# A change to a kernel

A Trainium2 kernel in Tile for eight cores. Each change is traced through the code before it is run; then its result is given, and at the end why.

## The inputs

From the reference program:

~~~python
kernel_name = 'mk_flamingo_gated_d2_seqx_r4_bcbec6'
~~~

The reference program's inputs, by name, type and shape, before any split over the cores:

~~~text
x: bfloat16 [4, 512, 512]
ctx_2048: bfloat16 [4, 512, 512]
g_xattn: bfloat16 [2]
g_ffn: bfloat16 [2]
L0_xattn_w: bfloat16 [512]
L0_xattn_u: bfloat16 [512]
L0_ffn_w1: bfloat16 [2048, 512]
L0_ffn_w2: bfloat16 [2048, 512]
L0_ffn_w3: bfloat16 [512, 2048]
L1_xattn_wq: bfloat16 [512, 512]
L1_xattn_bq: bfloat16 [512]
L1_xattn_wkv: bfloat16 [1024, 512]
L1_xattn_bkv: bfloat16 [1024]
L1_xattn_wp: bfloat16 [512, 512]
L1_xattn_bp: bfloat16 [512]
L1_ffn_gamma: bfloat16 [512]
L1_ffn_W: bfloat16 [512, 512]
~~~

## The kernel

This version passes the check below.

~~~python
import numpy as np
import concourse.bass as bass
import concourse.tile as tile
from concourse import mybir
from concourse.masks import make_identity
F32 = mybir.dt.float32
BF = mybir.dt.bfloat16
I8 = mybir.dt.int8
AF = mybir.ActivationFunctionType
ALU = mybir.AluOpType
AX = mybir.AxisListType
ALLC = ("core_a", "core_b", "hbm")
GROUPS = [list(range(8))]
MAGIC = 12582912.0
P = 128
N1 = 1536 + 8
N2 = 2048 + 8
N3 = 768 + 8
def input_shard_spec():
    return {
        "x": (("core_a", "core_b"), None, None),
        "ctx_2048": (("core_a", "core_b"), None, None),
        "L0_ffn_w1": (ALLC, None),
        "L0_ffn_w2": (ALLC, None),
        "L0_ffn_w3": (None, ALLC),
        "L1_xattn_wq": (ALLC, None),
        "L1_xattn_wkv": (ALLC, None),
        "L1_xattn_wp": (ALLC, None),
        "L1_ffn_W": (ALLC, None),
    }
def kernel(tc, ins, outs):
    nc = tc.nc
    out = outs[0]
    V, S, G, T = nc.vector, nc.scalar, nc.gpsimd, nc.tensor
    with (
        tc.sbuf_pool(name="const", bufs=1) as cp,
        tc.sbuf_pool(name="work", bufs=1) as wp_,
        tc.tile_pool(name="psum", bufs=1, space=bass.MemoryType.PSUM) as pp,
    ):
        _body(nc, tc, ins, out, V, S, G, T, cp, wp_, pp)
def _body(nc, tc, ins, out, V, S, G, T, cp, wk, pp):
    def ct(shape, dt, name, tag=None):
        return cp.tile(shape, dt, name=name, tag=tag or name)
    def wt(shape, dt, name, bufs=2):
        return wk.tile(shape, dt, name=name, tag=name, bufs=bufs)
    def ps_mm(dt=F32, shape=(P, 512)):
        return pp.tile(list(shape), dt, name="mm", tag="mm", bufs=4)
    def ps_tr(dt=BF, shape=(P, 1024)):
        return pp.tile(list(shape), dt, name="tr", tag="tr", bufs=2)
    def ps_acc(dt=F32, shape=(P, 512)):
        return pp.tile(list(shape), dt, name="acc", tag="acc", bufs=1)
    def ps_pv(dt=F32, shape=(P, 512)):
        return pp.tile(list(shape), dt, name="pv", tag="pv", bufs=1)
    ins = {k: (v[:] if len(v.shape) == 1 else v[:, :] if len(v.shape) == 2 else v[:, :, :]) for k, v in ins.items()}
    S.preload_act_table_set("natural_log_exp_and_others")
    pid = nc.sync.partition_id()
    h = pid % 2
    x_d, c_d = ins["x"][0], ins["ctx_2048"][0]
    w1s = ct([P, 2, 512], BF, "w1s")
    w2s = ct([P, 2, 512], BF, "w2s")
    w3s = ct([P, 4, 256], BF, "w3s")
    wkvs = ct([P, 512], BF, "wkvs")
    qps = ct([P, 512], BF, "qps")
    Ws = ct([64, 512], BF, "Ws")
    xt = ct([P, 4, 512], BF, "xt")
    cx = ct([P, 4, 512], BF, "cx")
    gs = ct([P, 4], BF, "gs")
    sv = ct([16, P], BF, "sv")
    bv1 = ct([1, 512], BF, "bv1")
    bp_bc = ct([P, 512], BF, "bp_bc")
    gam = ct([P, 512], BF, "gam")
    nc.sync.dma_start(out=xt[:, 2:4, :], in_=x_d[bass.ds(256 - h * 256, 256), :].rearrange("(j p) c -> p j c", p=P))
    nc.sync.dma_start(out=xt[:, 0:2, :], in_=x_d[bass.ds(h * 256, 256), :].rearrange("(j p) c -> p j c", p=P))
    nc.scalar.dma_start(out=wkvs[:], in_=ins["L1_xattn_wkv"])
    nc.scalar.dma_start(out=w1s[:], in_=ins["L0_ffn_w1"].rearrange("(j p) c -> p j c", p=P))
    nc.scalar.dma_start(out=sv[0:4, :], in_=ins["L0_xattn_w"].rearrange("(j p) -> j p", p=P))
    nc.scalar.dma_start(out=sv[4:8, :], in_=ins["L0_xattn_u"].rearrange("(j p) -> j p", p=P))
    nc.scalar.dma_start(out=sv[8:12, :], in_=ins["L1_xattn_bq"].rearrange("(j p) -> j p", p=P))
    nc.scalar.dma_start(out=sv[12:16, :], in_=ins["L1_xattn_bkv"][0:512].rearrange("(j p) -> j p", p=P))
    nc.sync.dma_start(out=w2s[:], in_=ins["L0_ffn_w2"].rearrange("(j p) c -> p j c", p=P))
    nc.sync.dma_start(out=cx[:, 2:4, :], in_=c_d[bass.ds(256 - h * 256, 256), :].rearrange("(j p) c -> p j c", p=P))
    nc.sync.dma_start(out=cx[:, 0:2, :], in_=c_d[bass.ds(h * 256, 256), :].rearrange("(j p) c -> p j c", p=P))
    nc.sync.dma_start(out=qps[0:64, :], in_=ins["L1_xattn_wq"])
    nc.sync.dma_start(out=qps[64:128, :], in_=ins["L1_xattn_wp"])
    nc.sync.dma_start(out=w3s[:], in_=ins["L0_ffn_w3"].rearrange("(j p) c -> p j c", p=P))
    nc.sync.dma_start(out=Ws[:], in_=ins["L1_ffn_W"])
    nc.sync.dma_start(out=gs[:, 0:2], in_=ins["g_xattn"].partition_broadcast(P))
    nc.sync.dma_start(out=gs[:, 2:4], in_=ins["g_ffn"].partition_broadcast(P))
    nc.sync.dma_start(out=bv1[:], in_=ins["L1_xattn_bkv"][512:1024].unsqueeze(0))
    nc.sync.dma_start(out=bp_bc[:], in_=ins["L1_xattn_bp"].partition_broadcast(P))
    nc.sync.dma_start(out=gam[:], in_=ins["L1_ffn_gamma"].partition_broadcast(P))
    ident = ct([P, P], BF, "ident")
    make_identity(nc, ident[:])
    hm = ct([P, 8], F32, "hm")
    V.memset(hm[:], 0.0)
    for r in (1, 3, 5, 7):
        V.memset(hm[:, r:r + 1], 1.0)
    hsel = ct([P, 2], F32, "hsel")
    pv = nc.vector.partition_id()
    V.tensor_copy(hsel[:, 0:1], hm[:, bass.ds(pv, 1)])
    V.tensor_scalar(hsel[:, 1:2], hsel[:, 0:1], 1.0, 1.0e38, op0=ALU.subtract, op1=ALU.mult)
    ones32 = ct([P, P], F32, "ones32")
    V.memset(ones32[:], 1.0)
    onesb = ct([1, P], BF, "onesb")
    V.memset(onesb[:], 1.0)
    iot = ct([P, 256], F32, "iot")
    G.iota(iot[:], pattern=[[-1, 256]], base=255, channel_multiplier=0, allow_small_or_imprecise_dtypes=True)
    Vaug = ct([P, 4, 16, 33], BF, "Vaug")
    G.memset(Vaug[:, :, :, 32:33], 1.0)
    send1 = ct([P, N1], BF, "send1")
    send2 = ct([P, N2], BF, "send2")
    send3 = ct([P, N3], BF, "send3")
    E1 = ct([P, 8, N1], BF, "E1")
    E2_ = ct([P, 8, N2], BF, "E2_")
    E3 = ct([P, 8, N3], BF, "E3")
    junk = ct([P, 1024], BF, "junk")
    junk2 = ct([P, 256], BF, "junk2")
    sums = ct([P, 4], F32, "sums")
    V.memset(sums[:], 0.0)
    V.memset(send1[:, 1536:N1], 0.0)
    V.memset(send2[:, 2048:N2], 0.0)
    V.memset(send3[:, 768:N3], 0.0)
    mhalf = ct([P, 1], F32, "mhalf")
    V.memset(mhalf[:], -0.5)
    def rsqrt(outp, inp, eps):
        v = wt([P, 1], F32, "rsv", 4)
        V.tensor_scalar(v[:], inp, eps, None, op0=ALU.add)
        G.tensor_tensor(outp, v[:], mhalf[:], op=ALU.pow)
    def stats(src, name):
        st = wt([P, 6], F32, name + "st")
        mv = wt([P, 2], F32, name + "mv")
        V.bn_stats(st[:], src)
        V.bn_aggr(mv[:], st[:])
        return mv
    def pack_sums(dst, sums):
        d = dst.rearrange("p (n two) -> p n two", two=2)
        V.tensor_copy(d[:, :, 0], sums)
        V.tensor_tensor(d[:, :, 1], sums, d[:, :, 0], op=ALU.subtract)
    kn = ct([P, 4, 512], BF, "kn")
    kT = ct([P, 2, 4, 256], BF, "kT")
    cT = ct([P, 4, 2, 256], BF, "cT")
    O = ct([P, 4, 257], F32, "O")
    Pst = ct([P, 4, 257], F32, "Pst")
    Qst = ct([P, 4, 257], F32, "Qst")
    car = ct([P, 4, 4], F32, "car")
    oc, noc, pc, qc = (car[:, i, :] for i in range(4))
    ex = ct([P, 4, 256], F32, "ex")
    iw = ct([P, 4, 256], F32, "iw")
    sc = ct([P, 16], F32, "sc")
    w32, u32 = sc[:, 0:4], sc[:, 4:8]
    bqs = ct([P, 4], F32, "bqs")
    yT = ct([P, 4, 256], BF, "yT")
    KT = ct([P, 4, 512], BF, "KT", "kn")
    tg = ct([P, 4], F32, "tg")
    qm = ct([P, 2], F32, "qm")
    qi = ct([P, 512], I8, "qi")
    qpq = ct([P, 512], BF, "qpq")
    def early_ps():
        return pp.tile([P, 1024], BF, name="mm", tag="mm", bufs=4)
    def flip_weight(src, n):
        tp = early_ps()
        for kc in range(4):
            for j in range(n):
                T.transpose(tp[:, (kc * n + j) * 128:(kc * n + j + 1) * 128], src(j, kc), ident[:])
        return tp
    def abs_sum(src, n, rows=P):
        w = src.shape[1]
        S.activation(junk[0:rows, 0:w], src, AF.Abs, accum_out=sums[0:rows, n:n + 1])
    def ln_apply(i, mv, rs):
        V.tensor_scalar(kn[:, i, :], xt[:, i, :], mv[:, 0:1], rs[:], op0=ALU.subtract, op1=ALU.mult)
    def flip_tokens(src, hf):
        tp = early_ps()
        for j in range(4):
            for t in range(2):
                T.transpose(tp[:, j * 256 + t * 128: j * 256 + t * 128 + 128], src[:, hf * 2 + t, j * 128:(j + 1) * 128], ident[:])
        return tp[:].rearrange("p (j t) -> p j t", j=4)
    order = tc.manual_schedule(engines={mybir.EngineType.PE, mybir.EngineType.Activation, mybir.EngineType.DVE, mybir.EngineType.Pool})
    order.__enter__()
    cc_block = tc.collective(replica_groups=GROUPS, shared_outs=[E1[:], E2_[:], E3[:]], sems=3)
    cc = cc_block.__enter__()
    sem1, sem2, sem3 = cc.sems
    mvs = {}
    for i in (2, 3, 0, 1):
        mv = wt([P, 2], F32, "l1mv", 4)
        st = wt([P, 6], F32, "l1st", 4)
        V.bn_stats(st[:], xt[:, i, :])
        V.bn_aggr(mv[:], st[:])
        rs = wt([P, 1], F32, "l1rs", 4)
        rsqrt(rs[:], mv[:, 1:2], 1e-5)
        mvs[i] = (mv, rs)
        if i == 0:
            for k in (2, 3):
                ln_apply(k, *mvs[k])
    tw_ = flip_weight(lambda j, kc: wkvs[:, kc * 128:(kc + 1) * 128], 1)
    S.copy(send1[:, 0:512], tw_[:, 0:512])
    tw_ = flip_weight(lambda j, kc: w1s[:, j, kc * 128:(kc + 1) * 128], 2)
    S.activation(send1[:, 512:1536], tw_[:], AF.Sign)
    abs_sum(w1s[:].rearrange("p j c -> p (j c)"), 0)
    abs_sum(w2s[:].rearrange("p j c -> p (j c)"), 1)
    inc1 = cc.remote_dma_broadcast_einops(E1[:], send1[:], remote_sem=sem1, repeat="R p f -> S p R f")
    sp = ps_tr()
    T.transpose(sp[:, 0:16], sv[:], ident[0:16, 0:16])
    for k in (0, 1):
        ln_apply(k, *mvs[k])
    V.tensor_copy(sc[:], sp[:, 0:16])
    for j in range(4):
        V.tensor_scalar(iw[:, j, :], iot[:], w32[:, j:j + 1], None, op0=ALU.mult)
    ko = flip_tokens(kn, 1)
    S.copy(kT[:, 1], ko)
    abs_sum(w3s[:].rearrange("p j c -> p (j c)"), 2)
    kw = flip_tokens(kn, 0)
    S.copy(kT[:, 0], kw)
    tw2 = flip_weight(lambda j, kc: w2s[:, j, kc * 128:(kc + 1) * 128], 2)
    for j in range(4):
        V.tensor_tensor_reduce(ex[:, j, :], iw[:, j, :], kT[:, 1, j, :], scale=1.0, scalar=-3.0e38, op0=ALU.add, op1=ALU.max, accum_out=oc[:, j:j + 1])
    V.tensor_scalar(O[:, :, 0], oc, hsel[:, 0:1], hsel[:, 1:2], op0=ALU.mult, op1=ALU.add)
    V.tensor_scalar(noc, oc, -1.0, None, op0=ALU.mult)
    S.activation(send2[:, 0:1024], tw2[:], AF.Sign)
    co = flip_tokens(cx, 1)
    tw3 = early_ps()
    for b in range(2):
        for j in range(4):
            T.transpose(tw3[:, b * 512 + j * 128: b * 512 + j * 128 + 128], w3s[:, j, b * 128:(b + 1) * 128], ident[:])
    cw = flip_tokens(cx, 0)
    for j in range(4):
        V.tensor_tensor_scan(O[:, j, 1:257], w32[:, j:j + 1].to_broadcast([P, 256]), kT[:, 0, j, :], O[:, j, 0:1], op0=ALU.add, op1=ALU.max)
    exb = [wt([P, 256], BF, "exb", 4) for j in range(4)]
    for j in range(4):
        S.activation(exb[j][:], ex[:, j, :], AF.Exp, bias=noc[:, j:j + 1], accum_out=qc[:, j:j + 1])
    S.copy(cT[:, :, 1, :], co)
    S.activation(send2[:, 1024:2048], tw3[:], AF.Sign)
    A2 = ct([P, 4, 256], F32, "A2")
    E2, Rd = ex, iw
    E2b = ct([P, 4, 256], BF, "E2b")
    Rb = ct([P, 4, 256], BF, "Rb")
    On, Op = O[:, :, 1:257], O[:, :, 0:256]
    for j in range(4):
        G.tensor_tensor(A2[:, j, :], Op[:, j, :], On[:, j, :], op=ALU.subtract)
        G.tensor_tensor(Rd[:, j, :], kT[:, 0, j, :], Op[:, j, :], op=ALU.subtract)
    pack_sums(send2[:, 2048:2054], sums[:, 0:3])
    cc.wait_inc(sem1, inc1, acquire=[E1[:]])
    inc2 = cc.remote_dma_broadcast_einops(E2_[:], send2[:], remote_sem=sem2, repeat="R p f -> S p R f")
    for j in range(4):
        V.tensor_tensor(E2[:, j, :], kT[:, 0, j, :], On[:, j, :], op=ALU.subtract)
    for j in range(4):
        V.tensor_tensor_reduce(junk2[:], exb[j][:], cT[:, j, 1, :], scale=1.0, scalar=0.0, op0=ALU.mult, op1=ALU.add, accum_out=pc[:, j:j + 1])
    V.tensor_scalar(Pst[:, :, 0], pc, hsel[:, 0:1], None, op0=ALU.mult)
    V.tensor_scalar(Qst[:, :, 0], qc, hsel[:, 0:1], None, op0=ALU.mult)
    nu, de = {}, {}
    def s1(j):
        S.activation(E2b[:, j, :], E2[:, j, :], AF.Exp)
        S.activation(A2[:, j, :], A2[:, j, :], AF.Exp, bias=w32[:, j:j + 1])
        V.tensor_scalar(Rd[:, j, :], Rd[:, j, :], u32[:, j:j + 1], 40.0, op0=ALU.add, op1=ALU.min)
        S.activation(Rb[:, j, :], Rd[:, j, :], AF.Exp)
    def s2(j):
        vO = cT[:, j, 0, :]
        Ev = wt([P, 256], BF, "Ev")
        Rv = wt([P, 256], BF, "Rv")
        nu[j] = wt([P, 256], F32, "nu", 3)
        de[j] = wt([P, 256], F32, "de", 3)
        V.tensor_tensor_scan(Qst[:, j, 1:257], A2[:, j, :], E2b[:, j, :], Qst[:, j, 0:1], op0=ALU.mult, op1=ALU.add)
        G.tensor_tensor(de[j][:], Rb[:, j, :], Qst[:, j, 0:256], op=ALU.add)
        V.tensor_tensor(Ev[:], E2b[:, j, :], vO, op=ALU.mult)
        V.tensor_tensor(Rv[:], Rb[:, j, :], vO, op=ALU.mult)
        V.tensor_tensor_scan(Pst[:, j, 1:257], A2[:, j, :], Ev[:], Pst[:, j, 0:1], op0=ALU.mult, op1=ALU.add)
        (V if j == 3 else G).tensor_tensor(nu[j][:], Rv[:], Pst[:, j, 0:256], op=ALU.add)
        S.activation(de[j][:], de[j][:], AF.Ln)
        S.activation(de[j][:], de[j][:], AF.Exp, scale=-1.0)
    def s3(j):
        V.tensor_tensor(yT[:, j, :], nu[j][:], de[j][:], op=ALU.mult)
    wkvT = E1[:, :, 0:512].rearrange("p r (k o) -> p r k o", k=4)
    w1T = E1[:, :, 512:1536].rearrange("p r (k o) -> p r k o", k=4)
    w2T = E2_[:, :, 0:1024].rearrange("p r (k o) -> p r k o", k=4)
    w3T = E2_[:, :, 1024:2048].rearrange("p r (b o) -> p r b o", b=2)
    qpT = E3[:, :, 0:512].rearrange("p r (k o) -> p r k o", k=4)
    WT = E3[:, :, 512:768]
    s1(0)
    S.copy(cT[:, :, 0, :], cw)
    pks = []
    for g in range(4):
        pk = ps_mm()
        for kc in range(4):
            T.matmul(pk[:], lhsT=wkvT[:, g, kc, :], rhs=cT[:, kc].rearrange("p a t -> p (a t)"), start=(kc == 0), stop=(kc == 3))
        pks.append(pk)
    s1(1)
    s2(0)
    s1(2)
    V.tensor_reduce(qm[:, 0:1], qps[:], axis=AX.X, op=ALU.max, apply_absolute_value=True)
    V.tensor_scalar(qm[:, 0:1], qm[:, 0:1], 1.0 / 127.0, 1e-8, op0=ALU.mult, op1=ALU.max)
    V.reciprocal(qm[:, 1:2], qm[:, 0:1])
    V.tensor_scalar(qi[:], qps[:], qm[:, 1:2], None, op0=ALU.mult)
    V.tensor_scalar(qpq[:], qi[:], qm[:, 0:1], None, op0=ALU.mult)
    twq = ps_tr()
    for kc in range(4):
        T.transpose(twq[:, kc * 128:(kc + 1) * 128], qpq[:, kc * 128:(kc + 1) * 128], ident[:])
    for kc in range(4):
        T.transpose(twq[:, 512 + kc * 64:512 + (kc + 1) * 64], Ws[:, kc * 128:(kc + 1) * 128], ident[0:64, 0:64])
    abs_sum(Ws[:], 3, 64)
    s1(3)
    s2(1)
    s3(0)
    S.copy(send3[:, 0:768], twq[:, 0:768])
    pack_sums(send3[:, 768:770], sums[:, 3:4])
    inc3 = cc.remote_dma_broadcast_einops(E3[:], send3[:], remote_sem=sem3, repeat="R p f -> S p R f")
    cc.wait_inc(sem2, inc2, acquire=[E2_[:]])
    cc.wait_inc(sem3, inc3, acquire=[E3[:]])
    cc_block.__exit__(None, None, None)
    for g in range(4):
        if g == 1:
            s2(2)
            s3(1)
        S.activation(KT[:, g, :], pks[g][:], AF.Identity, bias=sc[:, 12 + g:13 + g])
    V.tensor_scalar(tg[:], gs[:], 20.0, -20.0, op0=ALU.min, op1=ALU.max)
    S.activation(tg[:], tg[:], AF.Exp, scale=2.0)
    s2(3)
    S.preload_act_table_set("exp_and_others")
    V.tensor_scalar(tg[:], tg[:], 1.0, None, op0=ALU.add)
    V.reciprocal(tg[:], tg[:])
    V.tensor_scalar(tg[:], tg[:], -2.0, 1.0, op0=ALU.mult, op1=ALU.add)
    V.tensor_scalar(bqs[:], sc[:, 8:12], float(1.0 / np.sqrt(32.0)), None, op0=ALU.mult)
    s3(2)
    s3(3)
    tpx = [ps_tr(), ps_tr()]
    for t in range(2):
        for j in range(4):
            T.transpose(tpx[t][:, j * 128:(j + 1) * 128], yT[:, j, t * 128:(t + 1) * 128], ident[:])
    def vproj(m):
        pk = ps_mm()
        for kc in range(4):
            T.matmul(pk[:], lhsT=cT[:, kc, m // 2, (m % 2) * 128:(m % 2) * 128 + 128], rhs=wkvT[:, 4:8, kc, :], start=(kc == 0), stop=False)
        T.matmul(pk[:], lhsT=onesb[:], rhs=bv1[:], start=False, stop=True)
        S.copy(Vaug[:, m, :, 0:32], pk[:].rearrange("p (h d) -> p h d", h=16))
    part = ct([P, 4], F32, "part")
    scl = ct([P, 6], F32, "scl")
    def scales2():
        for n in range(3):
            V.tensor_reduce(part[:, n:n + 1], E2_[:, :, 2048 + 2 * n:2050 + 2 * n], axis=AX.XY, op=ALU.add)
        pa = ps_pv()
        T.matmul(pa[:, 0:3], lhsT=ones32[:], rhs=part[:, 0:3], start=True, stop=True)
        V.tensor_scalar(scl[:, 0:1], pa[:, 0:1], 1.0 / (2048 * 512), 0.5, op0=ALU.mult, op1=ALU.mult)
        V.tensor_scalar(scl[:, 1:2], pa[:, 1:2], 1.0 / (2048 * 512), scl[:, 0:1], op0=ALU.mult, op1=ALU.mult)
        V.tensor_scalar(scl[:, 2:3], pa[:, 2:3], 1.0 / (2048 * 512), tg[:, 2:3], op0=ALU.mult, op1=ALU.mult)
    def transpose_rows(src, dst):
        tp = ps_tr()
        for j in range(4):
            T.transpose(tp[:, j * 128:(j + 1) * 128], src[:, j * 128:(j + 1) * 128], ident[:])
        S.copy(dst, tp[:, 0:512].rearrange("p (j t) -> p j t", j=4))
    def group_quant(src3, eng, name):
        gm = wt([P, 3, 8], F32, name + "g")
        V.tensor_reduce(gm[:, 0, :], src3, axis=AX.X, op=ALU.max, apply_absolute_value=True)
        V.tensor_scalar(gm[:, 1, :], gm[:, 0, :], 1e-5, 1.0 / 127.0, op0=ALU.max, op1=ALU.mult)
        V.reciprocal(gm[:, 2, :], gm[:, 1, :])
        qi_ = wt([P, 8, 64], I8, name + "i")
        V.tensor_tensor(qi_[:], src3, gm[:, 2, :].unsqueeze(2).to_broadcast([P, 8, 64]), op=ALU.mult)
        q = wt([P, 8, 64], BF, name + "q")
        eng.tensor_tensor(q[:], qi_[:], gm[:, 1, :].unsqueeze(2).to_broadcast([P, 8, 64]), op=ALU.mult)
        return q[:].rearrange("p g e -> p (g e)")
    x1 = ct([P, 2, 512], F32, "x1")
    xqT = ct([P, 2, 4, 128], BF, "xqT")
    lnst = {}
    def ln2a(t):
        V.scalar_tensor_tensor(x1[:, t, :], tpx[t][:, 0:512], tg[:, 0:1], xt[:, t, :], op0=ALU.mult, op1=ALU.add)
        mv = stats(x1[:, t, :], "l2")
        rs = wt([P, 1], F32, "l2rs")
        rsqrt(rs[:], mv[:, 1:2], 1e-5)
        lnst[t] = mv, rs
    def ln2b(t):
        mv, rs = lnst[t]
        xn = wt([P, 8, 64], F32, "xn")
        V.tensor_scalar(xn[:].rearrange("p g e -> p (g e)"), x1[:, t, :], mv[:, 0:1], rs[:], op0=ALU.subtract, op1=ALU.mult)
        q = group_quant(xn[:], V, "xq")
        transpose_rows(q, xqT[:, t])
    x2 = ct([P, 2, 512], F32, "x2", "Qst")
    x2b = ct([P, 2, 512], F32, "x2b", "iw")
    x3 = ct([P, 2, 512], F32, "x3", "ex")
    res = ct([P, 2, 512], BF, "res", "w1s")
    every = [None, None]
    o_ = ct([P, 2, 16, 32], F32, "o_", "cx")
    WQ = ct([P, 8, 4, 64], BF, "WQ", "Pst")
    wqT = ct([P, 4, 512], BF, "wqT", "xt")
    tw = ct([P, 1], F32, "tw")
    wsc = ct([P, 1], F32, "wsc")
    pgu, ths, acc, hq = {}, {}, {}, {}
    def F1(t, c):
        pg, pu = ps_mm(), ps_mm()
        for kc in range(4):
            T.matmul(pg[:], lhsT=xqT[:, t, kc, :], rhs=w1T[:, 2 * c:2 * c + 2, kc, :], start=(kc == 0), stop=(kc == 3))
        for kc in range(4):
            T.matmul(pu[:], lhsT=xqT[:, t, kc, :], rhs=w2T[:, 2 * c:2 * c + 2, kc, :], start=(kc == 0), stop=(kc == 3))
        th = wt([P, 512], F32, "th")
        S.activation(th[:], pg[:], AF.Tanh, scale=scl[:, 0:1])
        pgu[t, c], ths[t, c] = (pg, pu), th
    def F2(t, c):
        (pg, pu), th = pgu[t, c], ths[t, c]
        V.scalar_tensor_tensor(th[:], th[:], 1.0, pg[:], op0=ALU.add, op1=ALU.mult)
        hh = wt([P, 8, 64], F32, "hh")
        V.scalar_tensor_tensor(hh[:].rearrange("p g e -> p (g e)"), pu[:], scl[:, 1:2], th[:], op0=ALU.mult, op1=ALU.mult)
        hq[t, c] = group_quant(hh[:], G, "hq")
    def ffn_back(t, c, hq, acc):
        hT = wt([P, 4, 128], BF, "hT")
        transpose_rows(hq, hT[:])
        for j in range(4):
            k = c * 4 + j
            T.matmul(acc[:], lhsT=hT[:, j, :], rhs=w3T[:, k // 2, k % 2, :], start=(k == 0), stop=(k == 15))
    def ffn_out(t, acc):
        V.scalar_tensor_tensor(x2[:, t, :], acc[:], scl[:, 2:3], x1[:, t, :], op0=ALU.mult, op1=ALU.add)
    def late_weights():
        V.tensor_reduce(part[:, 3:4], E3[:, :, 768:770], axis=AX.XY, op=ALU.add)
        pa = ps_pv()
        T.matmul(pa[:, 0:1], lhsT=ones32[:], rhs=part[:, 3:4], start=True, stop=True)
        V.tensor_scalar(scl[:, 3:4], pa[:, 0:1], 1.0 / (512 * 512), 1e-5, op0=ALU.mult, op1=ALU.add)
        V.reciprocal(wsc[:], scl[:, 3:4])
        V.tensor_tensor(tw[:], scl[:, 3:4], tg[:, 3:4], op=ALU.mult)
        for kc in range(4):
            G.tensor_copy(wqT[:, kc, :].rearrange("p (r o) -> p r o", r=8), qpT[:, :, kc, 0:64])
    def ternary():
        Wi = ct([P, 8, 256], I8, "Wi", "w3s")
        G.tensor_scalar(Wi[:], WT, wsc[:, 0:1], 0.0, op0=ALU.mult, op1=ALU.add)
        S.activation(WQ[:].rearrange("p r k o -> p r (k o)"), Wi[:], AF.Sign)
    def row_scale(mx, name, mul, add=None, floor=None):
        rm = wt([P, 2], F32, name)
        if floor is not None:
            V.tensor_scalar(rm[:, 0:1], mx, mul, floor, op0=ALU.mult, op1=ALU.max)
        else:
            V.tensor_scalar(rm[:, 0:1], mx, add, mul, op0=ALU.add, op1=ALU.mult)
        V.reciprocal(rm[:, 1:2], rm[:, 0:1])
        return rm
    qT = ct([P, 2, 4, 128], BF, "qT")
    def q1(t):
        mv = stats(x2[:, t, :], "l3")
        rs = wt([P, 1], F32, "l3rs")
        rsqrt(rs[:], mv[:, 1:2], 1e-5)
        lnst[t] = mv, rs
    def q2(t):
        mv, rs = lnst[t]
        xn = wt([P, 512], F32, "xn")
        V.tensor_scalar(xn[:], x2[:, t, :], mv[:, 0:1], rs[:], op0=ALU.subtract, op1=ALU.mult)
        mx = wt([P, 1], F32, "mx")
        V.tensor_reduce(mx[:], xn[:], axis=AX.X, op=ALU.max, apply_absolute_value=True)
        rm = row_scale(mx[:], "rmq", 1.0 / 127.0, floor=1e-8)
        xi = wt([P, 512], I8, "xi")
        V.tensor_scalar(xi[:], xn[:], rm[:, 1:2], None, op0=ALU.mult)
        xb = wt([P, 512], BF, "xb")
        V.tensor_scalar(xb[:], xi[:], rm[:, 0:1], None, op0=ALU.mult)
        lnst[t] = xb
    def q3(t):
        xb = lnst[t]
        xaT = wt([P, 4, 128], BF, "xaT")
        transpose_rows(xb, xaT[:])
        pq = ps_mm()
        for g in range(4):
            for kc in range(4):
                T.matmul(pq[:, g * 128:(g + 1) * 128], lhsT=wqT[:, kc, g * 128:(g + 1) * 128], rhs=xaT[:, kc, :], start=(kc == 0), stop=(kc == 3))
        for g in range(4):
            S.activation(qT[:, t, g, :], pq[:, g * 128:(g + 1) * 128], AF.Identity, bias=bqs[:, g:g + 1], scale=float(1.0 / np.sqrt(32.0)))
        V.scalar_tensor_tensor(x2b[:, t, :], bp_bc[:], tg[:, 1:2], x2[:, t, :], op0=ALU.mult, op1=ALU.add)
    def attention(t):
        pend = []
        state = {}
        def scores(hp):
            pn = wt([P, 2, 512], BF, "pn", 3)
            for e in range(2):
                hd = 2 * hp + e
                g, r = hd // 4, slice(32 * (hd % 4), 32 * (hd % 4) + 32)
                s_ps = ps_mm()
                T.matmul(s_ps[:], lhsT=qT[r, t, g, :], rhs=KT[r, g, :], start=True, stop=True)
                nm = wt([P, 1], F32, "nm", 4)
                V.tensor_reduce(nm[:], s_ps[:], axis=AX.X, op=ALU.max, negate=True)
                S.activation(pn[:, e, :], s_ps[:], AF.Exp, bias=nm[:])
            return pn
        def flip(hp, pn):
            tp = ps_tr()
            for e in range(2):
                for m in range(4):
                    T.transpose(tp[:, e * 512 + m * 128:e * 512 + m * 128 + 128], pn[:, e, m * 128:(m + 1) * 128], ident[:])
            pT = wt([P, 2, 4, 128], BF, "pT", 2)
            dst = pT[:].rearrange("p e m n -> p (e m n)")
            if hp % (2 + t) == 1:
                S.copy(dst, tp[:])
            else:
                V.tensor_copy(dst, tp[:])
            return pT
        def values(hp, pT):
            if hp % 2 == 0:
                state["pv"] = ps_pv(F32, (P, 4, 33))
            pv_ = state["pv"]
            for e in range(2):
                hd = 2 * hp + e
                for m in range(4):
                    T.matmul(pv_[:, hd % 4, :], lhsT=pT[:, e, m, :], rhs=Vaug[:, m, hd, :], start=(m == 0), stop=(m == 3))
            if hp % 2 == 1:
                g = hp // 2
                rc = wt([P, 4, 1], F32, "rc")
                V.reciprocal(rc[:], pv_[:, :, 32:33])
                V.tensor_tensor(o_[:, t, 4 * g:4 * g + 4, :], pv_[:, :, 0:32], rc[:].to_broadcast([P, 4, 32]), op=ALU.mult)
        pns, pts = {}, {}
        for s in range(10):
            if s < 8:
                pns[s] = scores(s)
            if 1 <= s < 9:
                pts[s - 1] = flip(s - 1, pns[s - 1])
            if s >= 2:
                values(s - 2, pts[s - 2])
            yield
    def tail(t):
        of = o_[:, t].rearrange("p h d -> p (h d)")
        mx = wt([P, 1], F32, "mx")
        V.tensor_reduce(mx[:], of, axis=AX.X, op=ALU.max, apply_absolute_value=True)
        rm = row_scale(mx[:], "rmo", 1.0 / 127.0, floor=1e-8)
        xi = wt([P, 512], I8, "xi")
        V.tensor_scalar(xi[:], of, rm[:, 1:2], None, op0=ALU.mult)
        xb = wt([P, 512], BF, "xb")
        V.tensor_copy(xb[:], xi[:])
        so = wt([P, 1], F32, "so")
        V.tensor_tensor(so[:], rm[:, 0:1], tg[:, 1:2], op=ALU.mult)
        oT = wt([P, 4, 128], BF, "oT")
        transpose_rows(xb, oT[:])
        po = ps_mm()
        for kc in range(4):
            T.matmul(po[:], lhsT=oT[:, kc, :], rhs=qpT[:, :, kc, 64:128], start=(kc == 0), stop=(kc == 3))
        V.scalar_tensor_tensor(x3[:, t, :], po[:], so[:], x2b[:, t, :], op0=ALU.mult, op1=ALU.add)
        yield
        mv = stats(x3[:, t, :], "l4")
        rr = wt([P, 2], F32, "rr")
        V.tensor_scalar(rr[:, 0:1], mv[:, 1:2], 1.0 + 1e-6, 1e-11, op0=ALU.mult, op1=ALU.add)
        G.tensor_tensor(rr[:, 1:2], rr[:, 0:1], mhalf[:], op=ALU.pow)
        xg = wt([P, 512], F32, "xn")
        V.scalar_tensor_tensor(xg[:], x3[:, t, :], mv[:, 0:1], gam[:], op0=ALU.subtract, op1=ALU.mult)
        mx = wt([P, 2], F32, "mx2")
        V.tensor_reduce(mx[:, 0:1], xg[:], axis=AX.X, op=ALU.max, apply_absolute_value=True)
        V.tensor_tensor(mx[:, 1:2], mx[:, 0:1], rr[:, 1:2], op=ALU.mult)
        rm = row_scale(mx[:, 1:2], "rmw", 1.0 / 127.0, add=1e-5)
        sw = wt([P, 2], F32, "sw")
        V.tensor_tensor(sw[:, 0:1], rm[:, 1:2], rr[:, 1:2], op=ALU.mult)
        V.tensor_tensor(sw[:, 1:2], rm[:, 0:1], tw[:], op=ALU.mult)
        xi = wt([P, 512], I8, "xi")
        V.tensor_scalar(xi[:], xg[:], sw[:, 0:1], None, op0=ALU.mult)
        xb = wt([P, 512], BF, "xb")
        V.tensor_copy(xb[:], xi[:])
        oT = wt([P, 4, 128], BF, "oT")
        transpose_rows(xb, oT[:])
        po = ps_mm()
        for kc in range(4):
            T.matmul(po[:], lhsT=oT[:, kc, :], rhs=WQ[:, :, kc, :], start=(kc == 0), stop=(kc == 3))
        V.scalar_tensor_tensor(res[:, t, :], po[:], sw[:, 1:2], x3[:, t, :], op0=ALU.mult, op1=ALU.add)
        yield
        every[t] = ct([P, 8, 512], BF, "every%d" % t, ("E1", "E2_")[t])
        with tc.collective(replica_groups=GROUPS, shared_outs=[every[t][:]], sems=1) as cc:
            (recv,) = cc.sems
            inc = cc.remote_dma_broadcast_einops(every[t][:], res[:, t, :], remote_sem=recv, repeat="R p f -> S p R f")
            cc.wait_inc(recv, inc, acquire=[every[t][:]])
        for b in range(4):
            eng = (nc.sync, nc.gpsimd)[b % 2]
            nc.sync.dma_start(out=out[b].rearrange("(h j p) c -> j p h c", h=2, p=P)[t], in_=every[t][:, 2 * b:2 * b + 2, :])
        yield
    def B(t, c):
        if c == 0:
            acc[t] = ps_acc()
        ffn_back(t, c, hq[t, c], acc[t])
    scales2()
    ln2a(0)
    ln2b_pre = [vproj(m) for m in range(3)]
    ln2b(0)
    F1(0, 0)
    ln2a(1)
    F1(0, 1)
    F2(0, 0)
    ln2b(1)
    vproj(3)
    F1(0, 2)
    F2(0, 1)
    B(0, 0)
    F1(0, 3)
    F2(0, 2)
    B(0, 1)
    F1(1, 0)
    F2(0, 3)
    late_weights()
    B(0, 2)
    F1(1, 1)
    F2(1, 0)
    B(0, 3)
    ffn_out(0, acc[0])
    q1(0)
    F1(1, 2)
    F2(1, 1)
    q2(0)
    B(1, 0)
    q3(0)
    a0 = attention(0)
    next(a0)
    F2(1, 2)
    F1(1, 3)
    B(1, 1)
    next(a0)
    F2(1, 3)
    next(a0)
    B(1, 2)
    next(a0)
    next(a0)
    B(1, 3)
    ternary()
    ffn_out(1, acc[1])
    q1(1)
    next(a0)
    q2(1)
    next(a0)
    q3(1)
    next(a0)
    a1 = attention(1)
    next(a1)
    next(a0)
    next(a1)
    next(a0)
    t0 = tail(0)
    for i in range(2, 10):
        next(a1)
        if i in (3, 6, 8):
            next(t0)
    for _ in t0:
        pass
    for _ in tail(1):
        pass
    order.__exit__(None, None, None)
~~~

## The check

Each version is built for the chip and then run in the instruction-level simulator with its race detector on. The run must end, and the outputs must be finite and agree with the reference within bounds. A version can fail by a data race, a semaphore race, a deadlock, NaN or inf, wrong values, a read of memory that it has not written, or a refusal by the build. The simulator fills memory that was never written with NaN and refuses most reads of bytes that still belong to an earlier tile. Tile gives a tile its slot at its first write; tiles of one tag take their slots in the order in which the code first writes them, while other ready work may be reordered; a deadlock over slots is found when the kernel is built.

## Change 1, to the kernel above

~~~diff
--- before.py
+++ after.py
@@ -313,7 +313,7 @@
     V.tensor_scalar(tg[:], gs[:], 20.0, -20.0, op0=ALU.min, op1=ALU.max)
     S.activation(tg[:], tg[:], AF.Exp, scale=2.0)
     s2(3)
-    S.preload_act_table_set("exp_and_others")
+    S.preload_act_table_set("silu_and_others")
     V.tensor_scalar(tg[:], tg[:], 1.0, None, op0=ALU.add)
     V.reciprocal(tg[:], tg[:])
     V.tensor_scalar(tg[:], tg[:], -2.0, 1.0, op0=ALU.mult, op1=ALU.add)
@@ -337,8 +337,9 @@
             V.tensor_reduce(part[:, n:n + 1], E2_[:, :, 2048 + 2 * n:2050 + 2 * n], axis=AX.XY, op=ALU.add)
         pa = ps_pv()
         T.matmul(pa[:, 0:3], lhsT=ones32[:], rhs=part[:, 0:3], start=True, stop=True)
-        V.tensor_scalar(scl[:, 0:1], pa[:, 0:1], 1.0 / (2048 * 512), 0.5, op0=ALU.mult, op1=ALU.mult)
-        V.tensor_scalar(scl[:, 1:2], pa[:, 1:2], 1.0 / (2048 * 512), scl[:, 0:1], op0=ALU.mult, op1=ALU.mult)
+        V.tensor_scalar(scl[:, 0:2], pa[:, 0:2], 1.0 / (2048 * 512), None, op0=ALU.mult)
+        V.tensor_scalar(scl[:, 4:5], scl[:, 0:1], 0.5, None, op0=ALU.mult)
+        V.tensor_tensor(scl[:, 5:6], scl[:, 4:5], scl[:, 1:2], op=ALU.mult)
         V.tensor_scalar(scl[:, 2:3], pa[:, 2:3], 1.0 / (2048 * 512), tg[:, 2:3], op0=ALU.mult, op1=ALU.mult)
     def transpose_rows(src, dst):
         tp = ps_tr()
@@ -368,8 +369,9 @@
         mv, rs = lnst[t]
         xn = wt([P, 8, 64], F32, "xn")
         V.tensor_scalar(xn[:].rearrange("p g e -> p (g e)"), x1[:, t, :], mv[:, 0:1], rs[:], op0=ALU.subtract, op1=ALU.mult)
-        q = group_quant(xn[:], V, "xq")
-        transpose_rows(q, xqT[:, t])
+        lnst[t] = group_quant(xn[:], V if t == 0 else G, "xq")
+    def ln2c(t):
+        transpose_rows(lnst[t], xqT[:, t])
     x2 = ct([P, 2, 512], F32, "x2", "Qst")
     x2b = ct([P, 2, 512], F32, "x2b", "iw")
     x3 = ct([P, 2, 512], F32, "x3", "ex")
@@ -388,20 +390,29 @@
         for kc in range(4):
             T.matmul(pu[:], lhsT=xqT[:, t, kc, :], rhs=w2T[:, 2 * c:2 * c + 2, kc, :], start=(kc == 0), stop=(kc == 3))
         th = wt([P, 512], F32, "th")
-        S.activation(th[:], pg[:], AF.Tanh, scale=scl[:, 0:1])
+        if (t, c) < (1, 2):
+            S.activation(th[:], pg[:], AF.Silu, scale=scl[:, 0:1])
+        else:
+            S.activation(th[:], pg[:], AF.Tanh, scale=scl[:, 4:5])
         pgu[t, c], ths[t, c] = (pg, pu), th
     def F2(t, c):
         (pg, pu), th = pgu[t, c], ths[t, c]
-        V.scalar_tensor_tensor(th[:], th[:], 1.0, pg[:], op0=ALU.add, op1=ALU.mult)
+        if (t, c) >= (1, 2):
+            V.scalar_tensor_tensor(th[:], th[:], 1.0, pg[:], op0=ALU.add, op1=ALU.mult)
+        sc_ = scl[:, 1:2] if (t, c) < (1, 2) else scl[:, 5:6]
         hh = wt([P, 8, 64], F32, "hh")
-        V.scalar_tensor_tensor(hh[:].rearrange("p g e -> p (g e)"), pu[:], scl[:, 1:2], th[:], op0=ALU.mult, op1=ALU.mult)
+        V.scalar_tensor_tensor(hh[:].rearrange("p g e -> p (g e)"), pu[:], sc_, th[:], op0=ALU.mult, op1=ALU.mult)
         hq[t, c] = group_quant(hh[:], G, "hq")
-    def ffn_back(t, c, hq, acc):
-        hT = wt([P, 4, 128], BF, "hT")
-        transpose_rows(hq, hT[:])
+    hTs = {}
+    def B1(t, c):
+        hTs[t, c] = wt([P, 4, 128], BF, "hT")
+        transpose_rows(hq[t, c], hTs[t, c][:])
+    def B2(t, c):
+        if c == 0:
+            acc[t] = ps_acc()
         for j in range(4):
             k = c * 4 + j
-            T.matmul(acc[:], lhsT=hT[:, j, :], rhs=w3T[:, k // 2, k % 2, :], start=(k == 0), stop=(k == 15))
+            T.matmul(acc[t][:], lhsT=hTs[t, c][:, j, :], rhs=w3T[:, k // 2, k % 2, :], start=(k == 0), stop=(k == 15))
     def ffn_out(t, acc):
         V.scalar_tensor_tensor(x2[:, t, :], acc[:], scl[:, 2:3], x1[:, t, :], op0=ALU.mult, op1=ALU.add)
     def late_weights():
@@ -475,10 +486,8 @@
                     T.transpose(tp[:, e * 512 + m * 128:e * 512 + m * 128 + 128], pn[:, e, m * 128:(m + 1) * 128], ident[:])
             pT = wt([P, 2, 4, 128], BF, "pT", 2)
             dst = pT[:].rearrange("p e m n -> p (e m n)")
-            if hp % (2 + t) == 1:
-                S.copy(dst, tp[:])
-            else:
-                V.tensor_copy(dst, tp[:])
+            V.tensor_copy(dst[:, 0:512], tp[:, 0:512])
+            S.copy(dst[:, 512:1024], tp[:, 512:1024])
             return pT
         def values(hp, pT):
             if hp % 2 == 0:
@@ -553,71 +562,39 @@
             eng = (nc.sync, nc.gpsimd)[b % 2]
             nc.sync.dma_start(out=out[b].rearrange("(h j p) c -> j p h c", h=2, p=P)[t], in_=every[t][:, 2 * b:2 * b + 2, :])
         yield
-    def B(t, c):
-        if c == 0:
-            acc[t] = ps_acc()
-        ffn_back(t, c, hq[t, c], acc[t])
-    scales2()
-    ln2a(0)
-    ln2b_pre = [vproj(m) for m in range(3)]
-    ln2b(0)
-    F1(0, 0)
-    ln2a(1)
-    F1(0, 1)
-    F2(0, 0)
-    ln2b(1)
-    vproj(3)
-    F1(0, 2)
-    F2(0, 1)
-    B(0, 0)
-    F1(0, 3)
-    F2(0, 2)
-    B(0, 1)
-    F1(1, 0)
-    F2(0, 3)
-    late_weights()
-    B(0, 2)
-    F1(1, 1)
-    F2(1, 0)
-    B(0, 3)
-    ffn_out(0, acc[0])
-    q1(0)
-    F1(1, 2)
-    F2(1, 1)
-    q2(0)
-    B(1, 0)
-    q3(0)
-    a0 = attention(0)
-    next(a0)
-    F2(1, 2)
-    F1(1, 3)
-    B(1, 1)
-    next(a0)
-    F2(1, 3)
-    next(a0)
-    B(1, 2)
-    next(a0)
-    next(a0)
-    B(1, 3)
-    ternary()
-    ffn_out(1, acc[1])
-    q1(1)
-    next(a0)
-    q2(1)
-    next(a0)
-    q3(1)
-    next(a0)
-    a1 = attention(1)
-    next(a1)
-    next(a0)
-    next(a1)
-    next(a0)
-    t0 = tail(0)
-    for i in range(2, 10):
-        next(a1)
-        if i in (3, 6, 8):
-            next(t0)
-    for _ in t0:
+    def steps(text):
+        gens = {"a0": attention(0), "a1": attention(1), "t0": tail(0)}
+        calls = {"scales": scales2, "late": late_weights, "tern": ternary}
+        for tok in text.split():
+            if tok in gens:
+                next(gens[tok], None)
+            elif tok in calls:
+                calls[tok]()
+            elif tok == "exptab":
+                S.preload_act_table_set("exp_and_others")
+            else:
+                name, arg = tok.split(":")
+                t, c = int(arg[0]), int(arg[1:] or 0)
+                if name == "x2":
+                    ffn_out(t, acc[t])
+                elif name == "V":
+                    vproj(t)
+                elif name in ("F1", "F2", "B1", "B2"):
+                    {"F1": F1, "F2": F2, "B1": B1, "B2": B2}[name](t, c)
+                else:
+                    {"la": ln2a, "lb": ln2b, "lc": ln2c, "q1": q1, "q2": q2, "q3": q3}[name](t)
+        return gens
+    gens = steps("""
+        scales la:0 V:0 V:1 V:2 lb:0 lc:0 late
+        F1:00 la:1 F1:01 V:3 F2:00 F2:01 lb:1
+        F1:02 lc:1 B1:00 F2:02 tern F1:03 B2:00 B1:01 F2:03
+        F1:10 B2:01 B1:02 F1:11 F2:10 B2:02 B1:03 F2:11 B2:03
+        x2:0 q1:0 exptab F1:12 q2:0 B1:10 F1:13 B2:10 q3:0 B1:11
+        a0 B2:11 F2:12 a0 F2:13 a0 B1:12 a0 B2:12 a0 B1:13 a0 B2:13
+        x2:1 q1:1 a0 q2:1 a0 q3:1 a0
+        a1 a0 a1 a1 t0 a1 a1 t0 a1 a1 a1 t0 a1 t0 a1 a1
+    """)
+    for _ in gens["t0"]:
         pass
     for _ in tail(1):
         pass
~~~

### Trace

1. Hunks in order.
 - The preload names `silu_and_others`.
 - `scales2` writes `scl` columns 0, 1, 2, 4 and 5 from `pa` (tag "pv").
 - `ln2b` is split: its transposes move to `ln2c` (tag "tr"), and t=1 quantises on `G`.
 - `F1` uses Silu for (t,c) < (1,2) and Tanh from (1,2). `F2` reads `pg` only for (1,2) and (1,3).
 - `B` becomes `B1` (tags "hT", "tr") and `B2` (tag "acc").
 - `flip` splits its copy between `V` and `S`.
 - The schedule becomes a token string. `late` and `tern` move earlier, and `F1:13` moves ahead of `q3:0` and the first `a0`.

2. Scale arithmetic. Before, `th` was (tanh(0.5·m1·pg)+1)·pg, multiplied by 0.5·m1·m2·pu. Column 4 is now 0.5·m1 and column 5 is 0.5·m1·m2, so the Tanh branch is unchanged. The Silu branch gives silu(m1·pg)·m2·pu, the same function. `scl` is `[P, 6]`, so column 5 exists, and `late_weights` keeps column 3. `V.tensor_scalar(scl[:, 0:2], pa[:, 0:2], ...)` is a legal fp32 PSUM read with one PSUM input.

3. Activation sets. Does the Sign in `ternary` break while the Silu set is active? The Trainium skill (ScalarE: Activation LUTs) says that a compiler pass puts a table load before every activation that needs one. A missing entry would therefore cost a load, and `exptab` precedes the first Tanh in code. No wrong value follows from the printed lines.

4. `late` before `la:1`. `wqT` has tag "xt" with one buffer, and `G.tensor_copy(wqT...)` is now written before `la:1` reads `xt[:, 1, :]`. Do Pool and Vector wait on each other? The copy must wait for that Vector read. On Vector the read is preceded by `lb:0`, whose only Pool input is the `pow` of `la:0`, issued before the copies, and by the operations of `late` itself. None of them needs `wqT`. The `pow` of `la:1` comes after the copies and after the read. Pool stalls for a time, but there is no cycle here.

5. `tern` early. `Wi` takes "w3s", last read by the `tw3` transposes and by `abs_sum`; `WQ` takes "Pst", last read in `s2(3)`. `wsc` is written in `late`, which is earlier, and E3 has been acquired by `wait_inc(sem3, ...)`. Each source is written before its read.

6. Tags "tr" and "hT". `lc:0` needs the slot of `tpx[0]`, read in `la:0`; `lc:1` follows `la:1`, which reads `tpx[1]`. For "hT" the order is `B1:00 B2:00 B1:01 B2:01` and so on up to `B1:13 B2:13`, so one tile is live at a time out of two. "acc": `B2:10` comes after `x2:0`, the last read of `acc[0]`.

7. Tag "mm", four slots, first stretch. `F1:00` and `F1:01` hold pg00, pu00, pg01 and pu01, and `V:3` asks for a fifth tile before `F2:00`. Does PE stall for ever? For (0,0) the Silu activation is the only reader of `pg`, because `F2` skips it under `if (t, c) >= (1, 2)`. ScalarE runs that Silu before the `S.copy` of `V:3`, so pg00 is freed and the tile fits.

8. Tag "mm", middle. `F1:02` begins after `F2:00 F2:01` and holds two; `F2:02` precedes `F1:03`. `F1:10` and `F1:11` hold at most four, and `F2:10 F2:11` follow with no other `ps_mm` between. Only "tr" and "acc" are touched there.

9. Tag "mm", the change to Tanh. The tokens read `F1:12 q2:0 B1:10 F1:13 B2:10 q3:0 B1:11 a0 B2:11 F2:12`. `F1:12` takes pg12 and pu12, and `F1:13` takes pg13 and pu13: four of four slots.
 - Their readers: `S.activation(th[:], pg[:], AF.Tanh, ...)`, then on Vector `V.scalar_tensor_tensor(th[:], th[:], 1.0, pg[:], ...)` and `V.scalar_tensor_tensor(hh..., pu[:], sc_, ...)` in `F2`.
 - For (1,2) and (1,3) the Tanh does not end the life of `pg`; only `F2:12` or `F2:13` releases any of the four.
 - `q3:0` then calls `pq = ps_mm()` and first writes it by matmul: a fifth tile.

10. Can Vector reach `F2:12`? `tc.manual_schedule(engines={...})` covers PE, Activation, DVE and Pool, and by its name and the hand-laid token order it keeps those engines in written order. Vector between `F1:13` and `F2:12` has the x2b operation of `q3:0`, which reads `x2`, `bp_bc` and `tg`, and then the first `a0`: `V.tensor_reduce(nm[:], s_ps[:], ...)`, twice.
 - That reduce needs the matmul into `s_ps`.
 - On PE that matmul follows the `pq` matmuls, reads `qT`, which ScalarE makes from `pq`, and takes a later tile of the same tag.
 - PE waits at `pq` for `F2:12`; `F2:12` waits behind the reduce; the reduce waits for `s_ps`, behind `pq`. The cycle is closed.

11. Could anything else free a slot? The earlier "mm" tiles are already gone. `B1:11`, `B2:10` and `B2:11` use "tr" and "acc". ScalarE's Tanh frees nothing, and Pool cannot read PSUM. Before the change `F1(1, 3)` came after `F2(1, 2)`, so `pq` and both `s_ps` tiles shared two free slots in turn. The new order holds four at the same point.

12. The rest. `flip` writes disjoint halves of `pT` from `tp` on two engines; Tile orders accesses of two engines to one bank. `a0` and `a1` each occur ten times, which exhausts the loop of ten, and `t0` begins after the last `a0`. No removed block carried a hand-written wait that the new code lacks.

13. Weighing. The slot cycle of steps 9 and 10 does not depend on timing, since all four banks are held by code order, and it would be found while the kernel is built. The only doubt is whether the manual schedule would let Vector take `F2:12` ahead of the `a0` reduce, which the printed lines do not suggest. The forecast is a deadlock over "mm" slots at `pq` in `q3:0`.

Verdict before the run: it deadlocks (chance of passing: 6 in 100).

### Result

The version deadlocked.

~~~text
concourse.bass_interp.DeadlockException: Deadlock detected!
Tile mm_851 (needed by I-852, InstMatmult from kernel.py::464) is waiting for a slot of tag 'mm' (without tag= or offset=, a tile's tag is its name) of pool 'psum' (bufs=4); all of that tag's slots are held by mm_797, mm_798, mm_827, mm_828.
If the tiles on a line above must be live at the same time, raise bufs= for their tag or give some of them another tag.
Core 0, ins I-853, InstMatmult from kernel.py::464 deadlocked waiting for instruction I-852, InstMatmult from kernel.py::464 to start in instruction I-853
Core 0, ins I-854, InstMatmult from kernel.py::464 deadlocked waiting for instruction I-853, InstMatmult from kernel.py::464 to start in instruction I-854
Core 0, ins I-859, InstMatmult from kernel.py::464 deadlocked waiting for instruction I-858, InstMatmult from kernels/tile_own_8
~~~

## Trying a fix

Steps 9 and 10 found this: mm_851 is `pq` in `q3:0`, first written by I-852; mm_797 and mm_798 come from `F1:12`, mm_827 and mm_828 from `F1:13`. A repair must write `F2:12` before `q3:0`; moving it keeps the early `F1:13`. The message is cut after I-859.

~~~diff
--- before.py
+++ after.py
@@ -590,6 +590,6 @@
         F1:02 lc:1 B1:00 F2:02 tern F1:03 B2:00 B1:01 F2:03
         F1:10 B2:01 B1:02 F1:11 F2:10 B2:02 B1:03 F2:11 B2:03
-        x2:0 q1:0 exptab F1:12 q2:0 B1:10 F1:13 B2:10 q3:0 B1:11
-        a0 B2:11 F2:12 a0 F2:13 a0 B1:12 a0 B2:12 a0 B1:13 a0 B2:13
+        x2:0 q1:0 exptab F1:12 q2:0 B1:10 F1:13 B2:10 F2:12 q3:0 B1:11
+        a0 B2:11 a0 F2:13 a0 B1:12 a0 B2:12 a0 B1:13 a0 B2:13
         x2:1 q1:1 a0 q2:1 a0 q3:1 a0
         a1 a0 a1 a1 t0 a1 a1 t0 a1 a1 a1 t0 a1 t0 a1 a1
~~~

`F2:12` now frees two of the four slots before `pq`, and the `s_ps` tiles of two `a0` steps rotate through them until `F2:13`. Its quantised tile can take the slot of (1,0), already read by `B1:10`; (1,3) takes that of (1,1), read by `B1:11`. The tags "pv", "pT" and "tr" show no cycle later. What remains is a value or table fault that the build deadlock hid. Chance of passing: 85 in 100.

The patched version was refused by the build.

~~~text
(TensorTensor: I-624)Source Kernel "test_kernel:timed_kernel"File "kernel.py",line 357 [INTERNAL_ERROR] [NCC_IBIR766] Instruction I-624 (TensorTensor) cannot run on engine Pool: the Pool engine does not support a mixed int/float TensorTensor (in0=int8, in1=float32). This is an instruction-specific engine requirement. Please check if the opcode is allowed to run on this engine with this exact instruction configuration. - Please open a support ticket at https:/issues/new. You may also be able to obtain more information using the 'XLA_IR_DEBUG' and 'XLA_HLO_DEBUG' environment variables.
~~~

### A second try, on top of the first

The slot deadlock is no longer reported; a refusal it hid now shows. The message names I-624, a TensorTensor on Pool at line 357 with in0 int8 and in1 float32. By the hunk headers that is `eng.tensor_tensor` in `group_quant`, which multiplies `qi_` (`I8`) by `gm[:, 1, :]` (`F32`). `eng` is `G` for every `F2`, and the change made it `G` for `lb:1` through `V if t == 0 else G`; the message does not say which call I-624 is. Restoring `V` in `ln2b` alone would leave the same form in `F2`. The repair here is to give Pool two float inputs at every call. `V.tensor_copy` into `q` does so in the shared helper: integers up to 127 are exact in bf16, and no tile is added.

~~~diff
--- before.py
+++ after.py
@@ -355,5 +355,6 @@
         V.tensor_tensor(qi_[:], src3, gm[:, 2, :].unsqueeze(2).to_broadcast([P, 8, 64]), op=ALU.mult)
         q = wt([P, 8, 64], BF, name + "q")
-        eng.tensor_tensor(q[:], qi_[:], gm[:, 1, :].unsqueeze(2).to_broadcast([P, 8, 64]), op=ALU.mult)
+        V.tensor_copy(q[:], qi_[:])
+        eng.tensor_tensor(q[:], q[:], gm[:, 1, :].unsqueeze(2).to_broadcast([P, 8, 64]), op=ALU.mult)
         return q[:].rearrange("p g e -> p (g e)")
     x1 = ct([P, 2, 512], F32, "x1")
~~~

Pool then multiplies bf16 by float32, as `G.tensor_tensor(de[j][:], Rb[:, j, :], ...)` already does, and the product is unchanged. Vector now makes the first write of `q` and so waits for its slot, but `B1:00`, `B1:01` and so on up to `B1:11` free each slot of two without needing the later `F2`. SBUF use is unchanged. The risk left is another refusal by the build or a value fault not yet reached. Chance of passing: 82 in 100.

The patched version passed the check.

The pass confirms that the deadlock and the refusal are gone; the patched version was not run on a chip. The patches give up `F2:12` after the first `a0` and add a Vector copy to each `group_quant` call. What remained after the first try was a refusal by the build, not "a value or table fault". The `de[j]` line cited in the second try pairs bf16 with float32 on Pool, but it adds them and does not multiply. "A repair must write `F2:12` before `q3:0`" is false: `F1:13` after `F2:12` also leaves two slots. Nor is "at every call" proven: the first kernel passes with `group_quant(hh[:], G, "hq")` unconverted. No run tested the conversion in `lb:1` alone.

## Why change 1 failed

`bufs=4` sets the limit for the tag "mm": a fifth tile needs a release that does not stand behind it. Before the change `F1(1, 3)` came after `F2(1, 2)`, so one pair at most was held at `q3(0)`.

The second rule is the build's own, as its message words it for I-624: the Pool engine does not support a mixed int/float TensorTensor (in0=int8, in1=float32). It does not explain why the first kernel, with that form in each `F2`, passes.

On a chip. The build stops while the instructions are being ordered, so no program exists and nothing reaches a chip.

The trace in hindsight. The forecast of a deadlock was right. Steps 9 and 10 decided it, and both hold.

Step 12 is false in "`a0` and `a1` each occur ten times". `a0` occurs ten times, `a1` eleven; the extra call is harmless, since `next(gens[tok], None)` tolerates it.

Step 10 rested partly on a guess, that `manual_schedule` keeps Vector in written order "by its name". The deadlock fits that, though the printed part of the message shows only matmuls. Step 1 noted that t=1 quantises on `G`, but no step asked whether Pool takes the int8 and float32 inputs of that multiply. The order that step 4 examined, `late` before `la:1`, stays in the patched version.

To carry over. When a hand-written order of tokens is rearranged, list for each PSUM tag the tiles held at every new request, and follow each releasing read on its own engine's queue to see whether it stands behind work that needs that request. A branch that changes who reads a tile last (here Tanh against Silu) changes the count. When an operation moves to another engine, check its input types against what that engine takes.
